# First full version of the pre-norm GNN layer in hand-synchronised Bass: node tables, windowed edge loop, output projection

A Trainium2 kernel in raw Bass, reviewed for correctness before it was run.

## The reference

~~~python
import numpy as np
import jax
import jax.numpy as jnp
def _softmax(x, axis=-1):
    return jax.nn.softmax(x, axis=axis)
def _gelu(x):
    return jax.nn.gelu(x, approximate=True)
def _silu(x):
    return jax.nn.silu(x)
def _sigmoid(x):
    return jax.nn.sigmoid(x)
def _layernorm(x, axis=-1, eps=1e-05):
    m = jnp.mean(x, axis=axis, keepdims=True)
    v = jnp.var(x, axis=axis, keepdims=True)
    return (x - m) / jnp.sqrt(v + eps)
def _scatter_add(tgt, idx, src, axis=0):
    return tgt.at[idx].add(src)
def _segment_sum(src, seg, n):
    return jax.ops.segment_sum(src, seg, n)
kernel_name = 'mk_gnn_preln_d1_gnn_r8_6d8190'
def setup_inputs(seed: int=0):
    np.random.seed(seed)
    _w = jnp.asarray
    def _rec_inputs():
        import jax
        import jax.numpy as jnp
        _gk = jax.random.key(seed)
        x = -0.0006008 + 1.001 * jax.random.normal(jax.random.fold_in(_gk, 1), (6250, 256), jnp.float32)
        _s = jax.random.randint(jax.random.fold_in(_gk, 2), (50000,), 0, 6250, jnp.int32)
        _d = jax.random.randint(jax.random.fold_in(_gk, 3), (50000,), 0, 6250, jnp.int32)
        _loop = jnp.arange(6250, dtype=jnp.int32)
        src = jnp.concatenate([_s, _d, _loop])
        dst = jnp.concatenate([_d, _s, _loop])
        _o = jnp.argsort(dst, stable=True)
        src = src[_o]
        dst = dst[_o]
        edge_attr_256 = -0.000128692 + 0.999872 * jax.random.normal(jax.random.fold_in(_gk, 12), (106250, 256), jnp.float32)
        return (x, src, dst, edge_attr_256)
    x, src, dst, edge_attr_256 = _rec_inputs()
    def _L0_gnn_setup():
        import jax, jax.numpy as jnp
        import numpy as np
        N_NODES = 1250
        N_EDGES = 20000
        D_IN = 256
        D_EDGE = 256
        D_HID = 256
        D_OUT = 256
        key = jax.random.key(seed)
        ks = jax.random.split(key, 12)
        s = 1.0 / np.sqrt(D_IN)
        se = 1.0 / np.sqrt(D_EDGE)
        sh = 1.0 / np.sqrt(D_HID)
        return {'nfeat': jax.random.normal(ks[0], (N_NODES, D_IN), dtype=jnp.float32), 'efeat': jax.random.normal(ks[1], (N_EDGES, D_EDGE), dtype=jnp.float32), 'src': jax.random.randint(ks[2], (N_EDGES,), 0, N_NODES, dtype=jnp.int32), 'dst': jax.random.randint(ks[3], (N_EDGES,), 0, N_NODES, dtype=jnp.int32), 'Wq': jax.random.uniform(ks[4], (D_IN, D_HID), jnp.float32, -s, s), 'bq': jax.random.uniform(ks[5], (D_HID,), jnp.float32, -s, s), 'Wk': jax.random.uniform(ks[6], (D_IN, D_HID), jnp.float32, -s, s), 'bk': jax.random.uniform(ks[7], (D_HID,), jnp.float32, -s, s), 'We': jax.random.uniform(ks[8], (D_EDGE, D_HID), jnp.float32, -se, se), 'be': jax.random.uniform(ks[9], (D_HID,), jnp.float32, -se, se), 'Wr': jax.random.uniform(ks[10], (D_HID, D_OUT), jnp.float32, -sh, sh), 'br': jax.random.uniform(ks[11], (D_OUT,), jnp.float32, -sh, sh)}
    _L0_gnn_all = _L0_gnn_setup()
    _L0_gnn_in = {k: v for k, v in _L0_gnn_all.items() if k in ('Wq', 'bq', 'Wk', 'bk', 'We', 'be', 'Wr', 'br')}
    del _L0_gnn_all
    return {'x': x, 'src': src, 'dst': dst, 'edge_attr_256': edge_attr_256, 'L0_gnn_Wq': _L0_gnn_in['Wq'], 'L0_gnn_bq': _L0_gnn_in['bq'], 'L0_gnn_Wk': _L0_gnn_in['Wk'], 'L0_gnn_bk': _L0_gnn_in['bk'], 'L0_gnn_We': _L0_gnn_in['We'], 'L0_gnn_be': _L0_gnn_in['be'], 'L0_gnn_Wr': _L0_gnn_in['Wr'], 'L0_gnn_br': _L0_gnn_in['br']}
def reference(x, src, dst, edge_attr_256, L0_gnn_Wq, L0_gnn_bq, L0_gnn_Wk, L0_gnn_bk, L0_gnn_We, L0_gnn_be, L0_gnn_Wr, L0_gnn_br):
    import jax
    import jax.numpy as jnp
    def _L0_gnn_ref(nfeat, efeat, src, dst, Wq, bq, Wk, bk, We, be, Wr, br):
        import jax, jax.numpy as jnp
        import numpy as np
        N_NODES = 1250
        N_EDGES = 20000
        D_IN = 256
        D_EDGE = 256
        D_HID = 256
        D_OUT = 256
        n_nodes = nfeat.shape[0]
        eq = nfeat @ Wq + bq
        ek = nfeat @ Wk + bk
        e = efeat @ We + be
        m = jax.nn.relu(eq[dst] + ek[src] + e)
        ft = jax.ops.segment_sum(m, dst, num_segments=n_nodes)
        return ft @ Wr + br
    h = jnp.maximum(_layernorm(x, axis=-1), 0.0)
    x = x + _L0_gnn_ref(h, edge_attr_256, src, dst, L0_gnn_Wq, L0_gnn_bq, L0_gnn_Wk, L0_gnn_bk, L0_gnn_We, L0_gnn_be, L0_gnn_Wr, L0_gnn_br)
    return x
_drawn_inputs = setup_inputs
def setup_inputs(seed=0):
    import zlib
    import numpy as np
    out = dict(_drawn_inputs(seed))
    spreads = {}
    factors = {'L0_gnn_br': 6.673}
    for name, (base, spread) in spreads.items():
        noise = np.random.default_rng([zlib.crc32(name.encode()), seed]).standard_normal(out[name].shape)
        drawn = base * np.exp(spread * noise) if base else spread * noise
        out[name] = jnp.asarray(drawn.astype(out[name].dtype))
    for name, factor in factors.items():
        out[name] = (out[name] * factor).astype(out[name].dtype)
    return out
~~~

## The kernel

A first version; none has passed the check yet.

The kernel normalises all nodes, projects them to K and Q tables in DRAM, then walks 208 groups of 512 destination-sorted edges. Each group touches a 48-node window, so the Q lookup and the segment sum become one-hot matmuls, while K rows are gathered by indirect DMA. Float32r high/low splits keep near-fp32 accuracy, and a run-time pass count covers inputs whose groups are wider than a window. Rings of two and four slots overlap the engines, and several buffers share memory across phases so that everything fits in SBUF.

~~~python
import numpy as np
import concourse.bass as bass
from concourse import mybir
from contextlib import ExitStack
LANES = 128
NODES = 6250
EDGES = 106250
D = 256
HALVES = D // LANES
BLOCKS = 50
ROWS = BLOCKS * LANES
TILES = 4
GROUP = TILES * LANES
GROUPS = -(-EDGES // GROUP)
UNROLL = 4
BODIES = GROUPS // UNROLL
CHUNKS = 2
GPART = GROUPS // CHUNKS
WIN = 48
PASSES = -(-NODES // WIN)
NO_NODE = -1
FAR = 1 << 20
EPS = 1e-5
XPARTS = 5
XPART = BLOCKS // XPARTS
NRING = 2
assert GROUPS % UNROLL == 0 and GROUPS % CHUNKS == 0 and PASSES * WIN <= ROWS
def gnn_program(nc, x, dst_groups, dst_lanes, src_lanes, edges, Wq, bq, Wk, bk, We, be, Wr, br, out):
    F32, F32R = mybir.dt.float32, mybir.dt.float32r
    I32, I16 = mybir.dt.int32, mybir.dt.int16
    ALU, ACT, AX = mybir.AluOpType, mybir.ActivationFunctionType, mybir.AxisListType
    k_table = nc.dram_tensor("k_table", (ROWS, D), F32, kind="Internal").ap()
    q_table = nc.dram_tensor("q_table", (2, ROWS, D), F32R, kind="Internal").ap()
    rel_table = nc.dram_tensor("rel_table", (GROUPS, GROUP), I16, kind="Internal").ap()
    range_table = nc.dram_tensor("range_table", (2, GROUPS), F32, kind="Internal").ap()
    x_blocks = x.rearrange("(b p) d -> b p d", p=LANES)
    out_blocks = out.rearrange("(b p) d -> b p d", p=LANES)
    k_blocks = k_table.rearrange("(b p) d -> b p d", p=LANES)
    q_blocks = q_table.rearrange("s (b p) d -> s b p d", p=LANES)
    ctx = ExitStack()
    with ctx:
        def sb(name, shape, dt):
            return ctx.enter_context(nc.sbuf_tensor(name, shape, dt))
        def pb(name, shape):
            return ctx.enter_context(nc.psum_tensor(name, shape, F32))
        def sem(name):
            return ctx.enter_context(nc.semaphore(name))
        ident = sb("ident", [LANES, LANES], F32)
        window_cols = sb("window_cols", [LANES, PASSES * WIN], I16)
        lane_raw = sb("lane_raw", [2 * WIN, PASSES], F32)
        lane_wrap = sb("lane_wrap", [2 * WIN, 1], F32)
        lane_node = sb("lane_node", [2 * WIN, PASSES], F32)
        lane_id = sb("lane_id", [2 * WIN, 1], F32)
        src_idx = sb("src_idx", [LANES, GROUPS, TILES], I32)
        dst_idx = sb("dst_idx", [LANES, GROUPS, TILES], I32)
        rel_idx = sb("rel_idx", [LANES, GROUPS, TILES], F32)
        rel_g = sb("rel_g", [GPART, CHUNKS, GROUP], I16)
        top_g = sb("top_g", [GPART, CHUNKS], F32)
        low_g = sb("low_g", [GPART, CHUNKS], F32)
        win_g = sb("win_g", [GPART, CHUNKS], F32)
        ranges = sb("ranges", [LANES, 2, GROUPS], F32)
        spans = sb("spans", [LANES, GROUPS], F32)
        span = sb("span", [LANES, 1], F32)
        narrow = sb("narrow", [LANES, 1], F32)
        win_f = sb("win_f", [LANES, GROUPS], F32)
        win_tab = sb("win_tab", [LANES, GROUPS], I32)
        n_pass = sb("n_pass", [LANES, 1], I32)
        w_hi = sb("w_hi", [LANES, HALVES, 2 * D], F32R)
        w_lo = sb("w_lo", [LANES, HALVES, 2 * D], F32R)
        we_hi = sb("we_hi", [LANES, HALVES, D], F32R)
        we_lo = sb("we_lo", [LANES, HALVES, D], F32R)
        wr_hi = sb("wr_hi", [LANES, HALVES, D], F32R)
        wr_lo = sb("wr_lo", [LANES, HALVES, D], F32R)
        bias = sb("bias", [LANES, 2 * D], F32)
        bias_e = sb("bias_e", [LANES, D], F32)
        bias_r = sb("bias_r", [LANES, D], F32)
        stats = sb("stats", [LANES, BLOCKS, 6], F32)
        norm = sb("norm", [LANES, 6, BLOCKS], F32)
        mean2, diff, var, root, rstd, shift = (norm[:, i, :] for i in range(6))
        hn = sb("hn", [LANES, NRING, D], F32)
        hT_hi = sb("hT_hi", [LANES, NRING, D], F32R)
        hT_lo = sb("hT_lo", [LANES, NRING, D], F32R)
        kq = sb("kq", [LANES, NRING, 2 * D], F32)
        q_hi = sb("q_hi", [LANES, NRING, D], F32R)
        q_lo = sb("q_lo", [LANES, NRING, D], F32R)
        ft = sb("ft", [LANES, HALVES, ROWS], F32)
        edge = sb("edge", [LANES, 4, HALVES, GROUP], F32)
        edge_hi = sb("edge_hi", [LANES, 2, HALVES, GROUP], F32R)
        edge_lo = sb("edge_lo", [LANES, 2, HALVES, GROUP], F32R)
        k_rows = sb("k_rows", [LANES, 4, TILES, D], F32)
        idx = sb("idx", [LANES, 4, TILES], I32)
        q_win = sb("q_win", [2 * WIN, 4, D], F32R)
        rel_row = sb("rel_row", [2 * WIN, 4, GROUP], I16)
        pick = sb("pick", [2 * WIN, 2, GROUP], F32R)
        send = sb("send", [LANES, 2, TILES, LANES], F32R)
        pre = sb("pre", [LANES, 2, TILES * D], F32)
        m_hi = sb("m_hi", [LANES, 2, TILES * D], F32R)
        m_lo = sb("m_lo", [LANES, 2, TILES * D], F32R)
        x_all = ft[:].rearrange("p h r -> p (h r)").rearrange("p (b d) -> p b d", d=D)
        xo = k_rows[:, 3, 0:NRING]
        dst_g = pre[0:GPART, 0, :].bitcast(I32).rearrange("p (c e) -> p c e", c=CHUNKS)
        dst_f = pre[0:GPART, 1, :].rearrange("p (c e) -> p c e", c=CHUNKS)
        w_raw = k_rows[:, 0].rearrange("p t d -> p (t d)").rearrange("p (h n) -> p h n", h=HALVES)
        we_raw = k_rows[:, 1, 0:HALVES]
        wr_raw = k_rows[:, 2, 0:HALVES]
        part = sb("part", [WIN, 2, D], F32)
        p_edge = pb("p_edge", [LANES, 2, TILES * D])
        p_sum = pb("p_sum", [LANES, 2, 512])
        p_turn = pb("p_turn", [LANES, 2, 512])
        s_dst = sem("dst_loaded")
        s_lanes = sem("lanes_loaded")
        s_wload = sem("weights_loaded")
        s_range = sem("range_stored")
        s_ranges = sem("ranges_loaded")
        s_rel = sem("rel_stored")
        s_prep = sem("prep_step")
        s_tab = sem("window_table_ready")
        s_wsplit = sem("weights_split")
        s_zero = sem("zeroed")
        s_const = sem("constants_ready")
        s_x = [sem(f"x_loaded_{c}") for c in range(XPARTS)]
        s_norm = sem("layernorm_step")
        s_var = sem("variance_ready")
        s_root = sem("deviation_ready")
        s_shift = sem("scale_and_shift_ready")
        s_stats = sem("row_statistics_ready")
        s_cleared = sem("ft_cleared")
        s_hn = sem("hn_ready")
        s_hT = sem("h_transposed")
        s_hhi = sem("hT_hi_ready")
        s_hlo = sem("hT_lo_ready")
        s_kqp = sem("kq_product_done")
        s_kq = sem("kq_ready")
        s_qhi = sem("q_hi_ready")
        s_qlo = sem("q_lo_ready")
        s_store = [sem(f"tables_stored_{u}") for u in range(NRING)]
        s_edge = [sem(f"edge_loaded_{u}") for u in range(UNROLL)]
        s_row = [sem(f"rel_row_loaded_{u}") for u in range(UNROLL)]
        s_win = [sem(f"q_window_loaded_{u}") for u in range(UNROLL)]
        s_rows = [sem(f"k_rows_gathered_{u}") for u in range(UNROLL)]
        s_idx = sem("idx_ready")
        s_ehi = sem("edge_hi_ready")
        s_elo = sem("edge_lo_ready")
        s_pick = sem("pick_ready")
        s_send = sem("send_ready")
        s_prod = sem("edge_product_done")
        s_pre = sem("pre_ready")
        s_mhi = sem("m_hi_ready")
        s_mlo = sem("m_lo_ready")
        s_sum = sem("sum_done")
        s_part = sem("part_ready")
        s_turn = sem("part_transposed")
        s_ft = sem("ft_added")
        s_xo = [sem(f"xo_loaded_{u}") for u in range(NRING)]
        s_fhi = sem("ft_hi_ready")
        s_flo = sem("ft_lo_ready")
        s_outp = sem("out_product_done")
        s_xbr = sem("x_plus_br_ready")
        s_fin = sem("out_ready")
        s_out = [sem(f"out_stored_{u}") for u in range(NRING)]
        def after(eng, semaphore, n):
            if isinstance(n, int) and n < 0:
                return
            eng.wait_ge(semaphore, n + 1)
        def stored(eng, b, u):
            if isinstance(b, int) and b < NRING:
                return
            eng.wait_ge(s_store[u], 3 * 16 // NRING * (b - u))
        def visit(it, u):
            body, slot = it + u // UNROLL, u % UNROLL
            return body, slot, body * UNROLL + slot, body // BODIES, body % BODIES
        def window_start(eng, w, ps):
            return nc.s_assert_within(eng.snap(w + ps * WIN), 0, ROWS - WIN, skip_runtime_bounds_check_because=(
                "either there is one pass, or the window table is all zeros"))
        def passes_of(eng):
            eng.wait_ge(s_tab, 1)
            return eng.value_load(n_pass[0:1, 0:1], min_val=1, max_val=PASSES) * BODIES
        block = ctx.enter_context(nc.Block())
        @block.sync
        def _(sp):
            sp.dma_start(dst_g[:], dst_groups.rearrange("(p c) e -> p c e", c=CHUNKS)).then_inc(s_dst, 16)
            for c in range(XPARTS):
                blocks = slice(c * XPART, (c + 1) * XPART)
                sp.dma_start(x_all[:, blocks, :], x_blocks[blocks].rearrange("b p d -> p b d")).then_inc(s_x[c], 16)
            for w_ap, dst in ((Wk, w_raw[:, :, 0:D]), (Wq, w_raw[:, :, D:2 * D])):
                sp.dma_start(dst, w_ap.rearrange("(h p) n -> p h n", p=LANES)).then_inc(s_wload, 16)
            sp.dma_start(we_raw[:], We.rearrange("(h p) n -> p h n", p=LANES)).then_inc(s_wload, 16)
            sp.dma_start(wr_raw[:], Wr.rearrange("(h p) n -> p h n", p=LANES)).then_inc(s_wload, 16)
            for b_ap, dst in ((bk, bias[:, 0:D]), (bq, bias[:, D:2 * D]), (be, bias_e[:]), (br, bias_r[:])):
                sp.dma_start(dst, b_ap.rearrange("(a n) -> a n", a=1).to_broadcast([LANES, D]))\
                    .then_inc(s_wload, 16)
            sp.dma_start(dst_idx[:], dst_lanes).then_inc(s_lanes, 16)
            sp.dma_start(src_idx[:], src_lanes).then_inc(s_lanes, 16)
            sp.wait_ge(s_prep, 4)
            sp.dma_start(range_table[0].rearrange("(p c) -> p c", c=CHUNKS), low_g[:]).then_inc(s_range, 16)
            sp.dma_start(range_table[1].rearrange("(p c) -> p c", c=CHUNKS), top_g[:]).then_inc(s_range, 16)
            sp.wait_ge(s_range, 32)
            sp.dma_start(ranges[:], range_table.unsqueeze(0).to_broadcast([LANES, 2, GROUPS]))\
                .then_inc(s_ranges, 16)
            def store_tables(b, u):
                after(sp, s_kq, b)
                after(sp, s_qhi, b)
                after(sp, s_qlo, b)
                def at(t):
                    return t[b] if isinstance(b, int) else t[bass.ds(b, 1)].rearrange("a p d -> (a p) d")
                sp.dma_start(at(k_blocks), kq[:, u, 0:D]).then_inc(s_store[u], 16)
                sp.dma_start(at(q_blocks[0]).bitcast(F32), q_hi[:, u, :].bitcast(F32)).then_inc(s_store[u], 16)
                sp.dma_start(at(q_blocks[1]).bitcast(F32), q_lo[:, u, :].bitcast(F32)).then_inc(s_store[u], 16)
            def load_edge(it, u):
                body, slot, n, _, gb = visit(it, u)
                after(sp, s_ehi, n - 4)
                after(sp, s_elo, n - 4)
                g = gb * UNROLL + slot
                src = edges[g] if isinstance(g, int) else edges[bass.ds(g, 1)].rearrange("a p h e -> (a p) h e")
                sp.dma_start(edge[:, slot], src).then_inc(s_edge[slot], 16)
            for u in range(UNROLL):
                load_edge(0, u)
            sp.wait_ge(s_prep, 13)
            sp.dma_start(rel_table.rearrange("(p c) e -> p c e", c=CHUNKS), rel_g[:]).then_inc(s_rel, 16)
            with sp.Fori(0, BLOCKS // NRING) as it:
                for u in range(NRING):
                    store_tables(NRING * it + u, u)
            def load_row(it, u):
                body, slot, n, _, gb = visit(it, u)
                after(sp, s_pick, n - 4)
                g = gb * UNROLL + slot
                sp.dma_start(rel_row[:, slot, :], rel_table[bass.ds(g, 1), :].to_broadcast([2 * WIN, GROUP]))\
                    .then_inc(s_row[slot], 16)
            def load_window(it, u):
                body, slot, n, ps, gb = visit(it, u)
                g = gb * UNROLL + slot
                w = sp.value_load(win_tab[0:1, bass.ds(g, 1)], min_val=0, max_val=NODES - WIN)
                w0 = window_start(sp, w, ps)
                after(sp, s_prod, n - 4)
                for s in range(2):
                    sp.dma_start(q_win[s * WIN:(s + 1) * WIN, slot, :].bitcast(F32),
                                 q_table[s, bass.ds(w0, WIN), :].bitcast(F32)).then_inc(s_win[slot], 16)
            sp.wait_ge(s_rel, 16)
            for u in range(UNROLL):
                load_row(0, u)
            bodies = passes_of(sp)
            for u in range(NRING):
                sp.wait_ge(s_store[u], 16 * 3 * (BLOCKS // NRING))
            for u in range(UNROLL):
                load_window(0, u)
            with sp.Fori(1, bodies) as it:
                for u in range(UNROLL):
                    load_edge(it, u)
                    load_row(it, u)
                    load_window(it, u)
            def load_xo(b, u):
                after(sp, s_xbr, b - NRING)
                src = x_blocks[b] if isinstance(b, int) else x_blocks[bass.ds(b, 1)].rearrange("a p d -> (a p) d")
                sp.dma_start(xo[:, u, :], src).then_inc(s_xo[u], 16)
            def store_out(b, u):
                after(sp, s_fin, b)
                dst = out_blocks[b] if isinstance(b, int) else out_blocks[bass.ds(b, 1)].rearrange("a p d -> (a p) d")
                sp.dma_start(dst, hn[:, u, :]).then_inc(s_out[u], 16)
            load_xo(0, 0)
            load_xo(1, 1)
            with sp.Fori(0, BLOCKS // NRING - 1) as it:
                for u in range(NRING):
                    load_xo(NRING * it + NRING + u, u)
                    store_out(NRING * it + u, u)
            for b in range(BLOCKS - NRING, BLOCKS):
                store_out(b, b % NRING)
            for u in range(NRING):
                sp.wait_ge(s_out[u], 16 * (BLOCKS // NRING))
        @block.gpsimd
        def _(pool):
            nc.gpsimd.memset(ident[:], 0.0).then_inc(s_zero, 1)
            nc.gpsimd.iota(lane_raw[:], pattern=[[WIN, PASSES]], base=0, channel_multiplier=1,
                           allow_small_or_imprecise_dtypes=True).then_inc(s_const, 1)
            nc.gpsimd.iota(lane_id[:], pattern=[[0, 1]], base=0, channel_multiplier=1,
                           allow_small_or_imprecise_dtypes=True).then_inc(s_const, 1)
            pool.wait_ge(s_zero, 1)
            nc.gpsimd.affine_select(out=ident[:], in_=ident[:], compare_op=ALU.not_equal, fill=1.0, base=0,
                                    pattern=[[-1, LANES]], channel_multiplier=1).then_inc(s_const, 1)
            nc.gpsimd.iota(window_cols[:], pattern=[[1, PASSES * WIN]], base=0, channel_multiplier=0,
                           allow_small_or_imprecise_dtypes=True).then_inc(s_const, 1)
            nc.gpsimd.memset(send[:].bitcast(F32), 0.0).then_inc(s_const, 1)
            def make_q_lo(b, u):
                after(pool, s_qhi, b)
                stored(pool, b, u)
                nc.gpsimd.tensor_tensor(q_lo[:, u, :], kq[:, u, D:2 * D], q_hi[:, u, :].bitcast(F32),
                                        ALU.subtract).then_inc(s_qlo, 1)
            for b in range(NRING):
                make_q_lo(b, b)
            with pool.Fori(1, BLOCKS // NRING) as it:
                for u in range(NRING):
                    make_q_lo(NRING * it + u, u)
            bodies = passes_of(pool)
            for u in range(NRING):
                pool.wait_ge(s_store[u], 48 * (BLOCKS // NRING))
            def gather(it, u):
                _, slot, n, _, _ = visit(it, u)
                after(pool, s_idx, n)
                after(pool, s_pre, n - 4)
                for j in range(TILES):
                    nc.gpsimd.indirect_dma_start(
                        out=k_rows[:, slot, j, :], out_offset=None, in_=k_table,
                        in_offset=bass.IndirectOffsetOnAxis(ap=idx[:, slot, j:j + 1], axis=0),
                    ).then_inc(s_rows[slot], 16)
            for u in range(UNROLL):
                gather(0, u)
            with pool.Fori(1, bodies) as it:
                for u in range(UNROLL):
                    gather(it, u)
            def add_br(b, u):
                pool.wait_ge(s_xo[u], 16 // NRING * (b - u) + 16)
                after(pool, s_fin, b - NRING)
                nc.gpsimd.tensor_tensor(kq[:, u, 0:D], xo[:, u, :], bias_r[:], ALU.add).then_inc(s_xbr, 1)
            for b in range(NRING):
                add_br(b, b)
            with pool.Fori(1, BLOCKS // NRING) as it:
                for u in range(NRING):
                    add_br(NRING * it + u, u)
        @block.scalar
        def _(act):
            act.wait_ge(s_wload, 16 * 8)
            nc.scalar.activation(w_hi[:], w_raw[:], ACT.Copy).then_inc(s_wsplit, 1)
            nc.scalar.activation(we_hi[:], we_raw[:], ACT.Copy).then_inc(s_wsplit, 1)
            nc.scalar.activation(wr_hi[:], wr_raw[:], ACT.Copy).then_inc(s_wsplit, 1)
            act.wait_ge(s_var, 1)
            nc.scalar.activation(root, var, ACT.Sqrt).then_inc(s_root, 1)
            act.wait_ge(s_shift, 1)
            def make_h(b, u):
                after(act, s_hT, b - NRING)
                nc.scalar.activation(hn[:, u, :], x_all[:, bass.ds(b, 1), :].rearrange("p b d -> p (b d)"), ACT.Relu,
                                     bias=shift[:, bass.ds(b, 1)], scale=rstd[:, bass.ds(b, 1)]).then_inc(s_hn, 1)
            def h_hi(b, u):
                after(act, s_hT, b)
                after(act, s_kqp, b - NRING)
                nc.scalar.activation(hT_hi[:, u, :], p_turn[:, u, 0:D], ACT.Copy).then_inc(s_hhi, 1)
            def round_q(b, u):
                after(act, s_kq, b)
                stored(act, b, u)
                nc.scalar.activation(q_hi[:, u, :], kq[:, u, D:2 * D], ACT.Copy).then_inc(s_qhi, 1)
            make_h(0, 0)
            make_h(1, 1)
            h_hi(0, 0)
            with act.Fori(1, BLOCKS // NRING) as it:
                make_h(NRING * it, 0)
                h_hi(NRING * it - 1, 1)
                round_q(NRING * it - 2, 0)
                make_h(NRING * it + 1, 1)
                h_hi(NRING * it, 0)
                round_q(NRING * it - 1, 1)
            h_hi(BLOCKS - 1, 1)
            round_q(BLOCKS - 2, 0)
            round_q(BLOCKS - 1, 1)
            def copy_idx(it, u):
                _, slot, n, _, gb = visit(it, u)
                after(act, s_pre, n - 4)
                nc.scalar.copy(idx[:, slot, :], src_idx[:, bass.ds(gb * UNROLL + slot, 1), :]
                               .rearrange("p a t -> p (a t)")).then_inc(s_idx, 1)
            def edge_high(it, u):
                body, slot, n, _, _ = visit(it, u)
                act.wait_ge(s_edge[slot], 16 * (body + 1))
                after(act, s_prod, n - 2)
                nc.scalar.activation(edge_hi[:, slot % 2], edge[:, slot], ACT.Copy).then_inc(s_ehi, 1)
            def message_high(it, u):
                _, slot, n, _, _ = visit(it, u)
                after(act, s_pre, n)
                after(act, s_sum, n - 2)
                nc.scalar.activation(m_hi[:, slot % 2, :], pre[:, slot % 2, :], ACT.Relu).then_inc(s_mhi, 1)
            def take_sum(it, u):
                _, slot, n, _, _ = visit(it, u)
                after(act, s_sum, n)
                after(act, s_turn, n - 2)
                nc.scalar.activation(part[:, slot % 2, :], p_sum[0:WIN, slot % 2, 0:D], ACT.Copy)\
                    .then_inc(s_part, 1)
            def steps(it, first=False, last=False):
                for u in range(UNROLL):
                    if not (first and u == 0):
                        take_sum(it, u - 1)
                    if not (last and u + 3 >= UNROLL):
                        copy_idx(it, u + 3)
                    if not (last and u + 2 >= UNROLL):
                        edge_high(it, u + 2)
                    message_high(it, u)
            act.wait_ge(s_lanes, 32)
            for u in range(3):
                copy_idx(0, u)
            for u in range(2):
                edge_high(0, u)
            bodies = passes_of(act)
            steps(0, first=True)
            with act.Fori(1, bodies - 1) as it:
                steps(it)
            steps(bodies - 1, last=True)
            take_sum(bodies, -1)
            def ft_high(b, u):
                after(act, s_outp, b - NRING)
                src = ft[:, :, bass.ds(b * LANES, LANES)]
                nc.scalar.activation(hT_hi[:, u, :].rearrange("p (h n) -> p h n", h=HALVES), src, ACT.Copy)\
                    .then_inc(s_fhi, 1)
            act.wait_ge(s_ft, bodies * UNROLL)
            for u in range(NRING):
                ft_high(u, u)
            with act.Fori(1, BLOCKS // NRING) as it:
                for u in range(NRING):
                    ft_high(NRING * it + u, u)
        @block.vector
        def _(dve):
            linked = {}
            def link(ins, chain=s_prep):
                linked[chain.name] = linked.get(chain.name, 0) + 1
                ins.then_inc(chain, 1)
                dve.wait_ge(chain, linked[chain.name])
            dve.wait_ge(s_dst, 16)
            link(nc.vector.tensor_reduce(top_g[:], dst_g[:], axis=AX.X, op=ALU.max))
            link(nc.vector.tensor_scalar(dst_f[:], dst_g[:], 0.0, float(FAR), ALU.is_lt, ALU.mult))
            link(nc.vector.tensor_tensor(dst_f[:], dst_f[:], dst_g[:], ALU.add))
            link(nc.vector.tensor_reduce(low_g[:], dst_f[:], axis=AX.X, op=ALU.min))
            for c in range(XPARTS):
                dve.wait_ge(s_x[c], 16)
                with dve.Fori(c * XPART, (c + 1) * XPART) as b:
                    last = nc.vector.bn_stats(stats[:, bass.ds(b, 1), :].rearrange("p b s -> p (b s)"),
                                              x_all[:, bass.ds(b, 1), :].rearrange("p b d -> p (b d)"))
                    last.then_inc(s_stats, 1)
            dve.wait_ge(s_stats, BLOCKS)
            link(nc.vector.tensor_tensor(mean2, stats[:, :, 1], stats[:, :, 4], ALU.add), s_norm)
            link(nc.vector.tensor_tensor(diff, stats[:, :, 1], stats[:, :, 4], ALU.subtract), s_norm)
            link(nc.vector.tensor_tensor(diff, diff, diff, ALU.mult), s_norm)
            link(nc.vector.tensor_tensor(var, stats[:, :, 2], stats[:, :, 5], ALU.add), s_norm)
            link(nc.vector.scalar_tensor_tensor(var, diff, D / 4.0, var, ALU.mult, ALU.add), s_norm)
            nc.vector.tensor_scalar(var, var, 1.0 / D, EPS, ALU.mult, ALU.add).then_inc(s_var, 1)
            dve.wait_ge(s_root, 1)
            link(nc.vector.reciprocal(rstd, root), s_norm)
            link(nc.vector.tensor_tensor(diff, rstd, rstd, ALU.mult), s_norm)
            link(nc.vector.tensor_tensor(diff, diff, var, ALU.mult), s_norm)
            link(nc.vector.tensor_scalar(diff, diff, -0.5, 1.5, ALU.mult, ALU.add), s_norm)
            link(nc.vector.tensor_tensor(rstd, rstd, diff, ALU.mult), s_norm)
            link(nc.vector.tensor_tensor(shift, mean2, rstd, ALU.mult), s_norm)
            nc.vector.tensor_scalar(shift, shift, -0.5, None, ALU.mult).then_inc(s_shift, 1)
            dve.wait_ge(s_wload, 16 * 8)
            nc.vector.tensor_tensor(bias[:, D:2 * D], bias[:, D:2 * D], bias_e[:], ALU.add).then_inc(s_wsplit, 1)
            dve.wait_ge(s_wsplit, 4)
            nc.vector.tensor_tensor(w_lo[:], w_raw[:], w_hi[:].bitcast(F32), ALU.subtract).then_inc(s_wsplit, 1)
            nc.vector.tensor_tensor(we_lo[:], we_raw[:], we_hi[:].bitcast(F32), ALU.subtract).then_inc(s_wsplit, 1)
            nc.vector.tensor_tensor(wr_lo[:], wr_raw[:], wr_hi[:].bitcast(F32), ALU.subtract).then_inc(s_wsplit, 1)
            dve.wait_ge(s_wsplit, 7)
            def h_lo(b, u):
                after(dve, s_hhi, b)
                after(dve, s_kqp, b - NRING)
                nc.vector.tensor_tensor(hT_lo[:, u, :], p_turn[:, u, 0:D], hT_hi[:, u, :].bitcast(F32),
                                        ALU.subtract).then_inc(s_hlo, 1)
            def add_bias(b, u):
                after(dve, s_kqp, b)
                stored(dve, b, u)
                nc.vector.tensor_tensor(kq[:, u, :], p_sum[:, u, :], bias[:], ALU.add).then_inc(s_kq, 1)
            h_lo(0, 0)
            h_lo(1, 1)
            add_bias(0, 0)
            dve.wait_ge(s_ranges, 16)
            link(nc.vector.tensor_tensor(spans[:], ranges[:, 1, :], ranges[:, 0, :], ALU.subtract))
            link(nc.vector.tensor_reduce(span[:], spans[:], axis=AX.X, op=ALU.max))
            link(nc.vector.tensor_scalar(narrow[:], span[:], float(WIN - 1), None, ALU.is_le))
            link(nc.vector.tensor_scalar(win_f[:], ranges[:, 0, :], float(NODES - WIN), narrow[:], ALU.min, ALU.mult))
            link(nc.vector.tensor_scalar(win_g[:], low_g[:], float(NODES - WIN), narrow[0:GPART, :],
                                         ALU.min, ALU.mult))
            link(nc.vector.tensor_copy(win_tab[:], win_f[:]))
            link(nc.vector.tensor_scalar(n_pass[:], narrow[:], float(1 - PASSES), float(PASSES), ALU.mult, ALU.add))
            for c in range(CHUNKS):
                link(nc.vector.tensor_scalar(rel_g[:, c, :], dst_g[:, c, :], win_g[:, c:c + 1], None, ALU.subtract))
            dve.wait_ge(s_const, 2)
            link(nc.vector.tensor_scalar(lane_wrap[:], lane_id[:], float(WIN), float(WIN), ALU.is_ge, ALU.mult))
            nc.vector.tensor_scalar(lane_node[:], lane_raw[:], lane_wrap[:], None, ALU.subtract).then_inc(s_tab, 1)
            dve.wait_ge(s_lanes, 32)
            link(nc.vector.tensor_tensor(rel_idx[:], dst_idx[:],
                                         win_f[:].unsqueeze(2).to_broadcast([LANES, GROUPS, TILES]), ALU.subtract))
            dve.wait_ge(s_tab, 1)
            with dve.Fori(1, BLOCKS // NRING) as it:
                h_lo(NRING * it, 0)
                add_bias(NRING * it - 1, 1)
                h_lo(NRING * it + 1, 1)
                add_bias(NRING * it, 0)
            add_bias(BLOCKS - 1, 1)
            def edge_low(it, u):
                body, slot, n, _, _ = visit(it, u)
                after(dve, s_ehi, n)
                after(dve, s_prod, n - 2)
                nc.vector.tensor_tensor(edge_lo[:, slot % 2], edge[:, slot], edge_hi[:, slot % 2].bitcast(F32),
                                        ALU.subtract).then_inc(s_elo, 1)
            def make_pick(it, u):
                body, slot, n, ps, _ = visit(it, u)
                dve.wait_ge(s_row[slot], 16 * (body + 1))
                after(dve, s_prod, n - 2)
                nc.vector.tensor_scalar(pick[:, slot % 2, :], rel_row[:, slot, :], lane_node[:, bass.ds(ps, 1)],
                                        None, ALU.is_equal).then_inc(s_pick, 1)
            def make_send(it, u):
                body, slot, n, ps, gb = visit(it, u)
                after(dve, s_sum, n - 2)
                rel = rel_idx[:, bass.ds(gb * UNROLL + slot, 1), :].rearrange("p a t -> p (a t)")
                nc.vector.tensor_tensor(
                    send[:, slot % 2, :, 0:WIN], rel.unsqueeze(2).to_broadcast([LANES, TILES, WIN]),
                    window_cols[:, bass.ds(ps * WIN, WIN)].unsqueeze(1).to_broadcast([LANES, TILES, WIN]),
                    ALU.is_equal).then_inc(s_send, 1)
            def add_rows(it, u):
                body, slot, n, _, _ = visit(it, u)
                after(dve, s_prod, n)
                dve.wait_ge(s_rows[slot], 16 * TILES * (body + 1))
                after(dve, s_mlo, n - 2)
                nc.vector.tensor_tensor(pre[:, slot % 2, :], p_edge[:, slot % 2, :],
                                        k_rows[:, slot].rearrange("p t d -> p (t d)"), ALU.add).then_inc(s_pre, 1)
            def message_low(it, u):
                _, slot, n, _, _ = visit(it, u)
                after(dve, s_mhi, n)
                after(dve, s_sum, n - 2)
                nc.vector.scalar_tensor_tensor(m_lo[:, slot % 2, :], pre[:, slot % 2, :], 0.0,
                                               m_hi[:, slot % 2, :].bitcast(F32), ALU.max, ALU.subtract)\
                    .then_inc(s_mlo, 1)
            def add_sum(it, u):
                _, slot, n, ps, gb = visit(it, u)
                w = dve.value_load(win_tab[0:1, bass.ds(gb * UNROLL + slot, 1)], min_val=0, max_val=NODES - WIN)
                w0 = window_start(dve, w, ps)
                after(dve, s_turn, n)
                after(dve, s_ft, n - 1)
                window = ft[:, :, bass.ds(w0, WIN)]
                nc.vector.tensor_tensor(window, window,
                                        p_turn[:, slot % 2, 0:HALVES * WIN].rearrange("p (h n) -> p h n", h=HALVES),
                                        ALU.add).then_inc(s_ft, 1)
            def steps(it, first=False, last=False):
                for u in range(UNROLL):
                    add_rows(it, u)
                    if not (last and u + 2 >= UNROLL):
                        edge_low(it, u + 2)
                        make_pick(it, u + 2)
                    make_send(it, u)
                    message_low(it, u)
                    if not (first and u == 0):
                        add_sum(it, u - 1)
            dve.wait_ge(s_const, 5)
            after(dve, s_hn, BLOCKS - 1)
            for u in range(2):
                edge_low(0, u)
                make_pick(0, u)
            nc.vector.memset(ft[:], 0.0).then_inc(s_cleared, 1)
            dve.wait_ge(s_cleared, 1)
            bodies = passes_of(dve)
            steps(0, first=True)
            with dve.Fori(1, bodies - 1) as it:
                steps(it)
            steps(bodies - 1, last=True)
            add_sum(bodies - 1, UNROLL - 1)
            def ft_low(b, u):
                after(dve, s_fhi, b)
                after(dve, s_outp, b - NRING)
                nc.vector.tensor_tensor(hT_lo[:, u, :].rearrange("p (h n) -> p h n", h=HALVES),
                                        ft[:, :, bass.ds(b * LANES, LANES)],
                                        hT_hi[:, u, :].bitcast(F32).rearrange("p (h n) -> p h n", h=HALVES),
                                        ALU.subtract).then_inc(s_flo, 1)
            def finish(b, u):
                after(dve, s_outp, b)
                after(dve, s_xbr, b)
                if not isinstance(b, int) or b >= NRING:
                    dve.wait_ge(s_out[u], 16 // NRING * (b - u))
                nc.vector.tensor_tensor(hn[:, u, :], p_sum[:, u, 0:D], kq[:, u, 0:D], ALU.add).then_inc(s_fin, 1)
            dve.wait_ge(s_ft, bodies * UNROLL)
            for u in range(NRING):
                ft_low(u, u)
            for u in range(NRING):
                finish(u, u)
                ft_low(NRING + u, u)
            with dve.Fori(1, BLOCKS // NRING - 1) as it:
                for u in range(NRING):
                    finish(NRING * it + u, u)
                    ft_low(NRING * it + NRING + u, u)
            for u in range(NRING):
                finish(BLOCKS - NRING + u, u)
        @block.tensor
        def _(pe):
            def split_product(target, a_hi, a_lo, b_hi, b_lo, stop=True):
                for h in range(HALVES):
                    for n, (a, b) in enumerate(((a_hi, b_hi), (a_hi, b_lo), (a_lo, b_hi))):
                        ins = nc.tensor.matmul(target, a(h), b[:, h, :], start=(h == 0 and n == 0),
                                               stop=(stop and h == HALVES - 1 and n == 2))
                return ins
            def turn_h(b, u):
                after(pe, s_hn, b)
                after(pe, s_hlo, b - NRING)
                for h in range(HALVES):
                    ins = nc.tensor.transpose(p_turn[:, u, h * LANES:(h + 1) * LANES],
                                              hn[:, u, h * LANES:(h + 1) * LANES], ident[:])
                ins.then_inc(s_hT, 1)
            def node_product(b, u):
                after(pe, s_hhi, b)
                after(pe, s_hlo, b)
                after(pe, s_kq, b - NRING)
                split_product(p_sum[:, u, :], lambda h: hT_hi[:, u, h * LANES:(h + 1) * LANES],
                              lambda h: hT_lo[:, u, h * LANES:(h + 1) * LANES], w_hi, w_lo).then_inc(s_kqp, 1)
            pe.wait_ge(s_const, 3)
            turn_h(0, 0)
            pe.wait_ge(s_wsplit, 7)
            turn_h(1, 1)
            node_product(0, 0)
            with pe.Fori(1, BLOCKS // NRING) as it:
                turn_h(NRING * it, 0)
                node_product(NRING * it - 1, 1)
                turn_h(NRING * it + 1, 1)
                node_product(NRING * it, 0)
            node_product(BLOCKS - 1, 1)
            def edge_product(it, u):
                body, slot, n, _, _ = visit(it, u)
                after(pe, s_ehi, n)
                after(pe, s_elo, n)
                after(pe, s_pick, n)
                pe.wait_ge(s_win[slot], 32 * (body + 1))
                after(pe, s_pre, n - 2)
                for j in range(TILES):
                    target = p_edge[:, slot % 2, j * D:(j + 1) * D]
                    tile = slice(j * LANES, (j + 1) * LANES)
                    split_product(target, lambda h: edge_hi[:, slot % 2, h, tile],
                                  lambda h: edge_lo[:, slot % 2, h, tile], we_hi, we_lo, stop=False)
                    ins = nc.tensor.matmul(target, pick[:, slot % 2, tile], q_win[:, slot, :],
                                           start=False, stop=True)
                ins.then_inc(s_prod, 1)
            def turn_part(it, u):
                _, slot, n, _, _ = visit(it, u)
                after(pe, s_part, n)
                after(pe, s_ft, n - 2)
                for h in range(HALVES):
                    ins = nc.tensor.transpose(p_turn[:, slot % 2, h * WIN:(h + 1) * WIN],
                                              part[:, slot % 2, h * LANES:(h + 1) * LANES], ident[0:WIN, 0:WIN])
                ins.then_inc(s_turn, 1)
            def window_sum(it, u):
                _, slot, n, _, _ = visit(it, u)
                after(pe, s_send, n)
                after(pe, s_mhi, n)
                after(pe, s_mlo, n)
                after(pe, s_part, n - 2)
                for j in range(TILES):
                    for m in (m_hi, m_lo):
                        ins = nc.tensor.matmul(p_sum[:, slot % 2, 0:D], send[:, slot % 2, j, :],
                                               m[:, slot % 2, j * D:(j + 1) * D],
                                               start=(j == 0 and m is m_hi), stop=(j == TILES - 1 and m is m_lo))
                ins.then_inc(s_sum, 1)
            def steps(it, first=False, last=False):
                for u in range(UNROLL):
                    if not (last and u + 1 >= UNROLL):
                        edge_product(it, u + 1)
                    if not (first and u == 0):
                        turn_part(it, u - 1)
                    window_sum(it, u)
            bodies = passes_of(pe)
            edge_product(0, 0)
            steps(0, first=True)
            with pe.Fori(1, bodies - 1) as it:
                steps(it)
            steps(bodies - 1, last=True)
            turn_part(bodies - 1, UNROLL - 1)
            def out_product(b, u):
                after(pe, s_fhi, b)
                after(pe, s_flo, b)
                after(pe, s_fin, b - NRING)
                split_product(p_sum[:, u, 0:D], lambda h: hT_hi[:, u, h * LANES:(h + 1) * LANES],
                              lambda h: hT_lo[:, u, h * LANES:(h + 1) * LANES], wr_hi, wr_lo).then_inc(s_outp, 1)
            for u in range(NRING):
                out_product(u, u)
            with pe.Fori(1, BLOCKS // NRING) as it:
                for u in range(NRING):
                    out_product(NRING * it + u, u)
def kernel(x, src, dst, edge_attr_256, L0_gnn_Wq, L0_gnn_bq, L0_gnn_Wk, L0_gnn_bk, L0_gnn_We, L0_gnn_be,
           L0_gnn_Wr, L0_gnn_br):
    import concourse.bacc as bacc
    from concourse.bass_utils import run_bass_kernel_spmd
    padded = GROUPS * GROUP
    x_rows = np.zeros((ROWS, D), np.float32)
    x_rows[:NODES] = x
    src_all = np.zeros((padded,), np.int32)
    src_all[:EDGES] = src
    dst_all = np.full((padded,), NO_NODE, np.int32)
    dst_all[:EDGES] = dst
    edge_all = np.zeros((padded, D), np.float32)
    edge_all[:EDGES] = edge_attr_256
    by_lane = lambda a: np.ascontiguousarray(a.reshape(GROUPS, TILES, LANES).transpose(2, 0, 1))
    arrays = {
        "x": x_rows,
        "dst_groups": dst_all.reshape(GROUPS, GROUP),
        "dst_lanes": by_lane(dst_all),
        "src_lanes": by_lane(src_all),
        "edges": np.ascontiguousarray(edge_all.reshape(GROUPS, GROUP, HALVES, LANES).transpose(0, 3, 2, 1)),
        "Wq": L0_gnn_Wq, "bq": L0_gnn_bq, "Wk": L0_gnn_Wk, "bk": L0_gnn_bk,
        "We": L0_gnn_We, "be": L0_gnn_be, "Wr": L0_gnn_Wr, "br": L0_gnn_br,
    }
    arrays = {f"in_{name}": np.ascontiguousarray(a) for name, a in arrays.items()}
    nc = bacc.Bacc("TRN2", target_bir_lowering=False, num_devices=1)
    args = [nc.dram_tensor(name, a.shape, mybir.dt.from_np(a.dtype), kind="ExternalInput").ap()
            for name, a in arrays.items()]
    out = nc.dram_tensor("out_rows", (ROWS, D), mybir.dt.float32, kind="ExternalOutput").ap()
    gnn_program(nc, *args, out)
    result = run_bass_kernel_spmd(nc, [arrays], core_ids=[0])
    return result.results[0]["out_rows"][:NODES]
~~~

## The check

The check is the build for the chip, then a run in the instruction-level simulator with its race detector on. The run must end, and the outputs must be finite and agree with the reference within bounds. The ways it can end:

A. it passes
B. a data race: two accesses to the same memory (SBUF, PSUM or DRAM) that nothing orders, a PSUM bank conflict among them
C. a semaphore race: a wait that different increments can meet, or an increment or clear that is not ordered with a wait and can change what the wait sees
D. deadlock or hang: instructions wait on each other for ever, whether the build finds the cycle, the simulator stops, or the run times out
E. NaN or inf turns up in an output or on the way
F. wrong values: finite, but they differ from the reference by more than the check allows
G. a read of memory that was never written or still holds another tile's data, or an access out of bounds
H. the build refuses the kernel: no space, an operand or instruction that the hardware rules do not allow, or a check of the builder such as low-precision accumulation
I. the chip stops the program with an error

## The review, before the run

**Space.** The SBUF tensors sum to about 211,000 bytes per partition. The Trainium skill's SBUF page leaves about 208 KiB (212,992 bytes), so it fits narrowly. PSUM uses 4 + 2 + 2 banks, exactly eight.

**Aliases.** These are the riskiest part.
- `x_all` lies in `ft`. The memset follows `after(dve, s_hn, BLOCKS - 1)` and the `s_stats` wait, so it is safe.
- `dst_g` and `dst_f` lie in `pre`. Their last reads are linked on the Vector engine before `add_rows`, so they are safe.
- `w_raw`, `we_raw` and `wr_raw` lie in `k_rows` slots 0 to 2. The gathers wait for every `s_store`, which follows `s_kq`, `s_kqp` and `s_wsplit` 7, so they are safe.
- `xo = k_rows[:, 3, 0:NRING]` is the live gather buffer of slot 3. This place deserves the least trust.

**The `xo` load.** After the edge loop, SP runs `load_xo(0, 0)` and `load_xo(1, 1)`. Their only guard is `after(sp, s_xbr, b - NRING)`. With b = 0 and 1 the argument is -2 and -1, and `after` returns without a wait.

SP's last waits come from body 51, slot 3, n = 207. They are `s_ehi`, `s_elo`, `s_pick` and `s_prod`, each at 204, so they cover group 203.
- `edge_product(203)` waits for `s_pre` of group 201, and `make_pick(203)` sits in Vector step 201. Only `add_rows(201)` is therefore known to be done.
- `add_rows(203)` still has to read `k_rows[:, 3]`.
- `gather(207)` waits for `s_pre` of 203, then writes the same slot.
- `add_rows(207)` reads it after that.

Nothing orders the two x loads against these accesses. SP runs ahead by design, so the loads can land in the middle of this sequence. Group 203 can read x in place of K rows, and `gather(207)` can overwrite x before `add_br` reads it. For b = 0 and 1 `add_br` waits only for `s_xo`, not for the last gather to land. SP needed a wait for `s_pre` at `bodies * UNROLL` before the first load.

**Node phase, found safe.**
- `turn_h(b)` waits for `s_hlo` of b-2, which follows the Scalar read of the same `p_turn` bank.
- `node_product` waits for `s_kq` of b-2. `kq`, `q_hi` and `q_lo` wait for 48 per earlier store, matching three DMAs of 16.
- The layernorm merge uses D/4 = 64 for two halves of 128, then one Newton step.

**Edge phase, found safe.**
- `edge`, `rel_row` and `q_win` are reloaded after `s_ehi`/`s_elo`, `s_pick` and `s_prod` of n-4.
- `idx` is rewritten and the gathers reissued after `s_pre` of n-4. `s_rows` gains 64 per visit, as its wait expects.
- `pre` waits for `s_mlo` of n-2. `m_hi`, `m_lo` and `send` wait for `s_sum` of n-2.
- `p_edge`, `p_sum` and `p_turn` are rewritten after `s_pre`, `s_part` and `s_ft` of n-2, on separate banks.
- Two column groups share a `p_edge` bank, but each finishes before the next start flag. By the skill's PSUM page that clears bits, not data.
- No wait cycle appears: `edge_high(n+2)` needs `s_prod` of n, which needs picks from step n-2.

**Semaphores.** `s_prep` reaches 13 exactly when both `rel_g` chunks are done. `s_wsplit` 4 needs all three Scalar increments and one Vector increment. `s_const` comes from one engine in order.

**Shapes and values.**
- Sorted edges average 17 per node, so 512 edges span about 30 nodes. Forty-eight nodes hold about 816 edges with a deviation near 28, so `narrow` is 1 and there is one pass.
- Padding has destination -1 and matches no window column.
- The unused columns of `send` are zeroed.

**Output phase.** `kq`, `hn`, `hT_hi`, `hT_lo` and `p_sum` are reused behind `s_ft`, `s_outp`, `s_xbr`, `s_fin` and `s_out`. Apart from the first `xo` loads, the ring is sound.

**Remaining build doubt.** `q_win` and `send` are written through an F32 bitcast and then read as float32r, and the loops use register division and modulo.

A 1%, B 86%, C 2%, D 2%, E 1%, F 2%, G 1%, H 4%, I 1%.

Forecast: B.

## The result

The version failed with a data race.

~~~text
RaceCondition: Single-core race (core 0)
WRITE(k_rows) without proper synchronization with prior op READ(k_rows) which is DVE instruction #1406, but this WRITE is only synchronized with DVE instructions through #1398. The current op is SDMA packets on HWDGE queue of SP (qSPDynamicHW) engines 0,1,2,3,4,5,6,7,8,9,10,11,12,13,14,15 (#1002 on engine 0).
Prior Instruction I-1568 : DVE TensorTensor wait:S[m_lo_ready]>=R[DVE_tmp_1459] out=[dt.float32@pre_set+1024:[[2048, 128], [1, 1024]]] in=[dt.float32@p_edge_set+1024:[[2048, 128], [1, 1024]], dt.float32@k_rows_set+3072:[[4096, 128], [1, 1024]]] op=AluOpType.add  update:S[pre_ready]++1
Current Instruction I-400 :  SP DMACopy out=[dt.float32@k_rows_set+3072:[[4096, 128], [1, 256]]] in=[dt.float32@in_x_set:[[256, 128], [1, 256]]] queue=qSPDynamicHW mode=Copy oob_is_err=True cce_op=AluOpType.bypass single_packet=False ant_dge_precooked=True  update:S[xo_loaded_0]+=16
~~~

## The repair

A later version passed the same check. Against the failing version:

~~~diff
--- before.py
+++ after.py
@@ -64,7 +64,7 @@
         narrow = sb("narrow", [LANES, 1], F32)
         win_f = sb("win_f", [LANES, GROUPS], F32)
         win_tab = sb("win_tab", [LANES, GROUPS], I32)
-        n_pass = sb("n_pass", [LANES, 1], I32)
+        more_passes = sb("more_passes", [LANES, 1], I32)
         w_hi = sb("w_hi", [LANES, HALVES, 2 * D], F32R)
         w_lo = sb("w_lo", [LANES, HALVES, 2 * D], F32R)
         we_hi = sb("we_hi", [LANES, HALVES, D], F32R)
@@ -103,7 +103,7 @@
         w_raw = k_rows[:, 0].rearrange("p t d -> p (t d)").rearrange("p (h n) -> p h n", h=HALVES)
         we_raw = k_rows[:, 1, 0:HALVES]
         wr_raw = k_rows[:, 2, 0:HALVES]
-        part = sb("part", [WIN, 2, D], F32)
+        part = sb("part", [LANES, 2, D], F32)
         p_edge = pb("p_edge", [LANES, 2, TILES * D])
         p_sum = pb("p_sum", [LANES, 2, 512])
         p_turn = pb("p_turn", [LANES, 2, 512])
@@ -138,6 +138,7 @@
         s_row = [sem(f"rel_row_loaded_{u}") for u in range(UNROLL)]
         s_win = [sem(f"q_window_loaded_{u}") for u in range(UNROLL)]
         s_rows = [sem(f"k_rows_gathered_{u}") for u in range(UNROLL)]
+        s_go = sem("gathers_may_start")
         s_idx = sem("idx_ready")
         s_ehi = sem("edge_hi_ready")
         s_elo = sem("edge_lo_ready")
@@ -174,7 +175,7 @@
                 "either there is one pass, or the window table is all zeros"))
         def passes_of(eng):
             eng.wait_ge(s_tab, 1)
-            return eng.value_load(n_pass[0:1, 0:1], min_val=1, max_val=PASSES) * BODIES
+            return eng.value_load(more_passes[0:1, 0:1], min_val=0, max_val=PASSES - 1) * BODIES + BODIES
         block = ctx.enter_context(nc.Block())
         @block.sync
         def _(sp):
@@ -256,6 +257,7 @@
                 after(sp, s_fin, b)
                 dst = out_blocks[b] if isinstance(b, int) else out_blocks[bass.ds(b, 1)].rearrange("a p d -> (a p) d")
                 sp.dma_start(dst, hn[:, u, :]).then_inc(s_out[u], 16)
+            sp.wait_ge(s_pre, bodies * UNROLL)
             load_xo(0, 0)
             load_xo(1, 1)
             with sp.Fori(0, BLOCKS // NRING - 1) as it:
@@ -296,6 +298,7 @@
                 _, slot, n, _, _ = visit(it, u)
                 after(pool, s_idx, n)
                 after(pool, s_pre, n - 4)
+                pool.sem_inc(s_go, 1)
                 for j in range(TILES):
                     nc.gpsimd.indirect_dma_start(
                         out=k_rows[:, slot, j, :], out_offset=None, in_=k_table,
@@ -368,7 +371,7 @@
                 _, slot, n, _, _ = visit(it, u)
                 after(act, s_sum, n)
                 after(act, s_turn, n - 2)
-                nc.scalar.activation(part[:, slot % 2, :], p_sum[0:WIN, slot % 2, 0:D], ACT.Copy)\
+                nc.scalar.activation(part[:, slot % 2, :], p_sum[:, slot % 2, 0:D], ACT.Copy)\
                     .then_inc(s_part, 1)
             def steps(it, first=False, last=False):
                 for u in range(UNROLL):
@@ -461,7 +464,8 @@
             link(nc.vector.tensor_scalar(win_g[:], low_g[:], float(NODES - WIN), narrow[0:GPART, :],
                                          ALU.min, ALU.mult))
             link(nc.vector.tensor_copy(win_tab[:], win_f[:]))
-            link(nc.vector.tensor_scalar(n_pass[:], narrow[:], float(1 - PASSES), float(PASSES), ALU.mult, ALU.add))
+            link(nc.vector.tensor_scalar(more_passes[:], narrow[:], float(1 - PASSES), float(PASSES - 1),
+                                         ALU.mult, ALU.add))
             for c in range(CHUNKS):
                 link(nc.vector.tensor_scalar(rel_g[:, c, :], dst_g[:, c, :], win_g[:, c:c + 1], None, ALU.subtract))
             dve.wait_ge(s_const, 2)
@@ -518,9 +522,8 @@
                 after(dve, s_turn, n)
                 after(dve, s_ft, n - 1)
                 window = ft[:, :, bass.ds(w0, WIN)]
-                nc.vector.tensor_tensor(window, window,
-                                        p_turn[:, slot % 2, 0:HALVES * WIN].rearrange("p (h n) -> p h n", h=HALVES),
-                                        ALU.add).then_inc(s_ft, 1)
+                turned = p_turn[:, slot % 2, 0:D].rearrange("p (h n) -> p h n", h=HALVES)[:, :, 0:WIN]
+                nc.vector.tensor_tensor(window, window, turned, ALU.add).then_inc(s_ft, 1)
             def steps(it, first=False, last=False):
                 for u in range(UNROLL):
                     add_rows(it, u)
@@ -621,8 +624,8 @@
                 after(pe, s_part, n)
                 after(pe, s_ft, n - 2)
                 for h in range(HALVES):
-                    ins = nc.tensor.transpose(p_turn[:, slot % 2, h * WIN:(h + 1) * WIN],
-                                              part[:, slot % 2, h * LANES:(h + 1) * LANES], ident[0:WIN, 0:WIN])
+                    ins = nc.tensor.transpose(p_turn[:, slot % 2, h * LANES:(h + 1) * LANES],
+                                              part[:, slot % 2, h * LANES:(h + 1) * LANES], ident[:])
                 ins.then_inc(s_turn, 1)
             def window_sum(it, u):
                 _, slot, n, _, _ = visit(it, u)
~~~

## Which parts matter

Each of these was run through the same check:

- only the part of the repair at lines 106 to 141 (from `part = sb("part", [WIN, 2, D], F32)`) of the failing version: was refused by the build ("AssertionError: activation partition size mismatch: AP[0] has 128 partitions, AP[1] has 48 partitions /   line 319, in gnn_program: @block.scalar /   line 389, in _: steps(0, first=True)")
- only the part of the repair at lines 521 to 625 (from `nc.vector.tensor_tensor(window, window,`) of the failing version: was refused by the build ("AssertionError: matmul contraction dimension (K) mismatch: lhsT has 48, rhs has 128 /   line 571, in gnn_program: @block.tensor /   line 647, in _: steps(0, first=True)")
- the repair without its part at lines 299 to 299 (from `for j in range(TILES):`) of the failing version: passed the check
- the repair without its part at lines 521 to 625 (from `nc.vector.tensor_tensor(window, window,`) of the failing version: was refused by the build ("AssertionError: matmul contraction dimension (K) mismatch: lhsT has 128, rhs has 48 /   line 576, in gnn_program: @block.tensor /   line 652, in _: steps(0, first=True)")

## Why

**The fault.** `xo = k_rows[:, 3, 0:NRING]` puts the x ring of the output phase inside slot 3 of the gather buffer, which is still live while the edge loop runs. SP reaches `load_xo(0, 0)` straight after its own edge loop. The only guard in that function is `after(sp, s_xbr, b - NRING)`. For b = 0 and 1 the argument is -2 and -1, and `after` returns at `if isinstance(n, int) and n < 0:` without a wait. The loads are therefore ordered only by what SP waited for earlier, for other buffers.

**What SP knew.** 208 groups in one pass give 52 bodies, so SP's last trip is body 51, slot 3, n = 207. There `load_window` waits for `s_prod` of 204, which is `edge_product(203)`. The tensor engine issues that product in step 202, after `window_sum(201)`. That sum waited for `s_mlo` of group 201, so the Vector engine is known only through `message_low(201)`.

**The message, counted out.** The numbers match if engine instructions are counted and register loads are not.
- The Vector engine executes 188 instructions up to and including the memset of `ft`.
- Group 0 then has five instructions and groups 1 to 205 have six each, so `add_rows(n)` is number 188 + 6n for n from 1 to 206.
- `message_low(201)` is four after `add_rows(201)`, which is 1394, so it is #1398. This is the limit printed by the tool.
- `add_rows(203)` is #1406, the printed reader. Its input `k_rows_set+3072` is slot 3.

The writer updates `xo_loaded_0`, reads `in_x_set` from its start and writes 256 elements per partition at the same offset, so it is `load_xo(0, 0)`. The match also shows that the run took one pass.

More of the same lies behind that pair. `gather(207)` and `add_rows(207)` use slot 3 too, and nothing orders the x loads against them. `load_xo(1, 1)` has the same gap.

**What removes it.** The line is `sp.wait_ge(s_pre, bodies * UNROLL)` ahead of the two loads. `s_pre` reaches 208 only when `add_rows(207)` has completed. That instruction waited for `s_rows[slot]`, so the last gather into slot 3 has landed as well. Every reader and writer of slot 3 in the edge phase is then finished. This is a cure: it supplies the missing order and does not hide the conflict.

**What has nothing to do with it.**
- `pool.sem_inc(s_go, 1)` is not needed: the repair without it passed.
- Widening `part` to 128 partitions, the matching copy in `take_sum`, the full-size transposes and the reader in `add_sum` belong together. Parts of that set taken alone, or the repair without the reader and transposes, were refused for mismatched sizes. None of these lines touches `k_rows` or SP's waits.
- `more_passes` yields the same `bodies`: 0 × 52 + 52 or 130 × 52 + 52, against 1 × 52 or 131 × 52.

**What the evidence does not settle.** No run applied the new wait alone, and none left only it out. That it alone would make the failing version pass is not run. The first report ended that run, so a second fault behind it, which the wider `part` or `more_passes` may serve, is not excluded.

## On a chip

It would very likely do harm on a chip: an x load landing early gives `add_rows(203)` or `add_rows(207)` x in place of K rows, and a gather landing late replaces x before `add_br` reads it; both stay intact only if the timing happens to avoid each of these. This rests on the code and on the Trainium skill's page "DMA: Bandwidth & Descriptors", by which only a wait on a completion semaphore orders DMAs; no chip run is shown.

## The review in hindsight

The review named the cause and chose the right letter. The deciding step was to distrust the alias, evaluate the only guard at its first two trips ("the argument is -2 and -1, and `after` returns without a wait"), and then list SP's last real waits with numbers.

That led to "`add_rows(203)` still has to read `k_rows[:, 3]`", which is the reader the tool printed as #1406. The wait it asked for, `s_pre` at `bodies * UNROLL`, is the line the repair added.

One bound was looser than it could be. The review took its limit from `s_pre` and `make_pick(203)`; following the tensor engine's order through `window_sum(201)` gives `message_low(201)`, the exact #1398. The conclusion about `add_rows` is the same either way. The estimate of one pass was borne out by the same count.

## What to carry to other kernels

When a buffer of one phase is an alias of a ring slot of another, look for an explicit wait on the last reader and last writer of that slot before the first new write. A ring guard of the form "wait for trip b minus depth" is empty for the first trips, so those trips inherit only what the engine happened to wait for earlier. Put numbers on that inherited order at the final trip of the preceding loop, since an engine that prefetches can leave its loop several groups ahead of the consumer.
